# A change to a kernel

A Trainium2 kernel in Tile for eight cores. Each change is traced through the code before it is run; then its result is given, and at the end why.

## The inputs

From the reference program:

~~~python
kernel_name = 'mk_sandwich_d1_jaxref_r4_9dda8c'
~~~

The reference program's inputs, by name, type and shape, before any split over the cores:

~~~text
L0_attn_x: bfloat16 [1, 4096, 256]
L0_attn_ln1_g: bfloat16 [256]
L0_attn_ln1_b: bfloat16 [256]
L0_attn_ln2_g: bfloat16 [256]
L0_attn_ln2_b: bfloat16 [256]
L0_attn_att_mix_k: bfloat16 [1, 1, 256]
L0_attn_att_mix_v: bfloat16 [1, 1, 256]
L0_attn_att_mix_r: bfloat16 [1, 1, 256]
L0_attn_time_decay: bfloat16 [256]
L0_attn_time_first: bfloat16 [256]
L0_attn_Wk: bfloat16 [256, 256]
L0_attn_Wv: bfloat16 [256, 256]
L0_attn_Wr: bfloat16 [256, 256]
L0_attn_Wo: bfloat16 [256, 256]
L0_attn_ffn_mix_k: bfloat16 [1, 1, 256]
L0_attn_ffn_mix_r: bfloat16 [1, 1, 256]
L0_attn_Wk_ffn: bfloat16 [1024, 256]
L0_attn_Wr_ffn: bfloat16 [256, 256]
L0_attn_Wv_ffn: bfloat16 [256, 1024]
L0_ffn_w1s: bfloat16 [256, 1024]
L0_ffn_w2s: bfloat16 [256, 1024]
L0_ffn_w3s: bfloat16 [1024, 256]
L0_ffn_W1: bfloat16 [8, 256, 1024]
L0_ffn_W2: bfloat16 [8, 256, 1024]
L0_ffn_W3: bfloat16 [8, 1024, 256]
L0_ffn_Wg: bfloat16 [256, 8]
~~~

## The kernel

This version passes the check below. Parts that the changes do not touch are left out, as marked.

~~~python
import numpy as np
import ml_dtypes
import concourse.bass as bass
import concourse.tile as tile
from concourse import mybir
from concourse.libnrt import PhysicalAddress, get_dma_mask_from_physical, logical_to_physical_core_id
F32 = mybir.dt.float32
BF16 = mybir.dt.bfloat16
FP16 = mybir.dt.float16
AF = mybir.ActivationFunctionType
OP = mybir.AluOpType
AX = mybir.AxisListType
NCORES = 8
T = 512
C = 256
FF = 1024
NE = 8
CAP = 96
SL = NE * CAP
ST = CAP + 1
BIG = 1.0e30
def input_shard_spec():
    return {}
def _tables():
    tab = np.zeros((NCORES, 24), np.float32)
    for c in range(NCORES):
        for r in range(NCORES):
            tab[c, r] = 512.0 * (c - 1 - r) if r < c else 0.0
            tab[c, 8 + r] = 0.0 if r < c else -BIG
        m = 1.0 if c > 0 else 0.0
        tab[c, 16] = m
        tab[c, 17] = (m - 1.0) * BIG
    cf = np.zeros((128, 513 + 32 + 32 + 8 + 32), np.float32)
    cf[:, 0:513] = np.arange(513, dtype=np.float32)[None]
    cf[:, 513:545] = np.tile(np.arange(8, dtype=np.float32) * ST, 4)[None]
    cf[:, 545:577] = np.tile(8.0 - np.arange(8, dtype=np.float32), 4)[None]
# ... lines 37 to 45 left out
    ch = np.zeros((128, SL + 256), np.float16)
# ... lines 47 to 50 left out
def kernel(tc, ins, outs):
    nc = tc.nc
    ET = mybir.EngineType
    FB_ENG = (ET.Activation, ET.PE, ET.DVE, ET.SP, ET.Pool)
    SKIP = "a count of 512 tokens"
    nc.scalar.preload_act_table_set("natural_log_exp_and_others")
    I = {k.replace("L0_", "").replace("attn_", ""): v[tuple(slice(None) for _ in v.shape)] for k, v in ins.items()}
# ... lines 58 to 60 left out
    V, S, G, PE = nc.vector, nc.scalar, nc.gpsimd, nc.tensor
    SYNC = mybir.DependencyInfo(mybir.DependencyClass.Sync, mybir.DependencyReason.DATA)
    NOSYNC = mybir.DependencyInfo(mybir.DependencyClass.NoSync, mybir.DependencyReason.DATA)
# ... lines 64 to 68 left out
    d_ch = nc.inline_tensor(chn, name="chn")
    pid = nc.sync.partition_id()
    from contextlib import ExitStack
    with ExitStack() as es:
        cst = es.enter_context(tc.sbuf_pool(name="cst", bufs=1))
        wts = es.enter_context(tc.sbuf_pool(name="wts", bufs=1))
        act = es.enter_context(tc.sbuf_pool(name="act", bufs=1))
        es1 = ExitStack()
        p1 = es1.enter_context(tc.sbuf_pool(name="p1", bufs=1))
        esA = ExitStack()
        raww = esA.enter_context(tc.sbuf_pool(name="raww", bufs=1))
        def t(shape, dt=F32, name=None, pool=cst, **k):
            return pool.tile(shape, dt, name=name, **k)
        xb = t([128, 4, C], BF16, "xb")
        nc.sync.dma_start(out=xb[:], in_=xin[bass.ds(pid * T, T), :].rearrange("(i p) c -> p i c", p=128))
        prA = t([5, C], BF16, "prA")
        prB = t([6, C], BF16, "prB")
        for n, k in enumerate(["att_mix_k", "att_mix_v", "ln1_g", "ln1_b", "att_mix_r"]):
            nc.gpsimd.dma_start(out=prA[n:n + 1, :], in_=I[k].flatten().unsqueeze(0))
        raw = {}
        cb = t([128, 386], BF16, "cb")
        nc.scalar.dma_start(out=cb[:], in_=d_cb[:])
        for n in ["Wk", "Wv", "Wr"]:
# ... lines 92 to 96 left out
        idb, trib, oneb, anti = cb[:, 0:128], cb[:, 128:256], cb[:, 256:384], cb[0:2, 384:386]
        tab = t([128, 24], F32, "tab")
        nc.sync.dma_start(out=tab[:], in_=d_tab[bass.ds(pid, 1), :].squeeze(0).partition_broadcast(128))
        for n, k in enumerate(["time_decay", "time_first", "ln2_g", "ln2_b", "ffn_mix_k", "ffn_mix_r"]):
            nc.gpsimd.dma_start(out=prB[n:n + 1, :], in_=I[k].flatten().unsqueeze(0))
# ... lines 102 to 105 left out
        for n in ["Wo", "Wr_ffn"]:
            raw[n] = t([128, 2, C], BF16, "raw" + n, raww)
            nc.sync.dma_start(out=raw[n][:], in_=I[n].rearrange("(h p) c -> p h c", p=128))
        raw["Wk_ffn"] = t([128, 8, C], BF16, "rawWkf", p1)
        nc.sync.dma_start(out=raw["Wk_ffn"][:], in_=I["Wk_ffn"].rearrange("(h p) c -> p h c", p=128))
        raw["Wv_ffn"] = t([128, 2, FF], BF16, "rawWvf", p1)
        nc.sync.dma_start(out=raw["Wv_ffn"][:], in_=I["Wv_ffn"].rearrange("(h p) c -> p h c", p=128))
        wg = t([128, 2, NE], BF16, "wg")
        nc.sync.dma_start(out=wg[:], in_=I["ffn_Wg"].rearrange("(h p) e -> p h e", p=128))
        ch = t([128, SL + 256], FP16, "ch")
        nc.sync.dma_start(out=ch[:], in_=d_ch[:])
# ... lines 117 to 122 left out
        def loadw(e, pool, after=None):
            a = t([128, 2, FF], BF16, f"w1_{e}", pool)
            b = t([128, 2, FF], BF16, f"w2_{e}", pool)
            c = t([128, 8, C], BF16, f"w3_{e}", pool)
            s1 = I["ffn_w1s"] if e == 0 else I["ffn_W1"][e - 1]
            s2 = I["ffn_w2s"] if e == 0 else I["ffn_W2"][e - 1]
            s3 = I["ffn_w3s"] if e == 0 else I["ffn_W3"][e - 1]
            for d in (nc.sync.dma_start(out=a[:], in_=s1.rearrange("(h p) f -> p h f", p=128)),
                      nc.sync.dma_start(out=b[:], in_=s2.rearrange("(h p) f -> p h f", p=128)),
                      nc.sync.dma_start(out=c[:], in_=s3.rearrange("(h p) c -> p h c", p=128))):
                if after is not None:
                    tc.add_manual_dep(d.ins, after.ins.name, SYNC, reason="the exchange goes first")
            w1.append(a); w2.append(b); w3.append(c)
        for e in range(2):
            loadw(e, wts)
        neghalf = t([128, 8], F32, "neghalf")
        V.memset(neghalf[:], -0.5)
        epsc = t([128, 4], F32, "epsc")
# ... lines 141 to 143 left out
        x0 = t([128, 4, C], F32, "x0", p1)
        x0h = t([1, C], F32, "x0h", p1)
        x1 = t([128, 4, C], F32, "x1", p1)
        x1h = t([1, C], F32, "x1h", p1)
        with es1:
# ... lines 149 to 151 left out
            warm = t([128, 512], BF16, "warm", wk)
            V.memset(warm[:], 0.0)
            wps = ps1.tile([128, 512], F32, name="wps", tag="pj", bufs=4)
            def keep_warm(n, after=None):
                for _ in range(n):
                    m = PE.matmul(wps[:], lhsT=warm[:, 0:128], rhs=warm[:], start=True, stop=True, skip_group_check=True)
                    if after is not None:
                        tc.add_manual_dep(m.ins, after.ins.name, SYNC, reason="keeps the PE clock up")
# ... lines 160 to 163 left out
            def P(n, h):
                return prm[:, h, n:n + 1]
            def params(src, n0, n):
                p = ps1.tile([128, 512], BF16, name="pp_ps", tag="tr", bufs=3)
                for h in range(2):
                    PE.transpose(p[:, h * 16:h * 16 + n], src[:, h * 128:(h + 1) * 128], idb[0:n, 0:n])
                V.tensor_copy(prm[:, :, n0:n0 + n], p[:, 0:32].rearrange("p (h n) -> p h n", h=2)[:, :, 0:n])
                V.tensor_scalar(omx[:, :, n0:n0 + n], prm[:, :, n0:n0 + n], -1.0, 1.0, OP.mult, OP.add)
            WA, WB = {}, {}
            def transw(n, eng=None):
                p = ps1.tile([128, 2, C], BF16, name="wtp", tag="tr", bufs=3)
                for cc in range(2):
                    for dd in range(2):
                        PE.transpose(p[:, cc, dd * 128:(dd + 1) * 128], raw[n][:, dd, cc * 128:(cc + 1) * 128], idb)
                w = t([128, 2, C], BF16, "T" + n, p1)
                if eng is V:
                    V.tensor_copy(w[:], p[:])
                else:
                    S.copy(w[:], p[:])
                return w
            def mixw(w, n, mixn):
                a = t([128, 2, C], BF16, "A" + n, p1)
                b = t([128, 2, C], BF16, "B" + n, p1)
                for cc in range(2):
                    V.tensor_scalar(a[:, cc, :], w[:, cc, :], prm[:, cc, mixn:mixn + 1], None, OP.mult)
                    V.tensor_scalar(b[:, cc, :], w[:, cc, :], omx[:, cc, mixn:mixn + 1], None, OP.mult)
                return a, b
            TW = {n: transw(n) for n in ("Wk", "Wv")}
# ... lines 192 to 208 left out
            params(prA, 0, 5)
# ... lines 210 to 216 left out
            tails = ps1.tile([128, 16], F32, name="tails", tag="tail")
            for h in range(2):
                p = ps1.tile([128, 512], BF16, name="xnTp", tag="tr", bufs=3)
# ... lines 220 to 232 left out
            params(prB, TD, 6)
# ... lines 234 to 238 left out
            V.tensor_scalar(u60[:], prm[:, :, TF], -1.0, 40.0, OP.mult, OP.add)
# ... lines 240 to 242 left out
            def proj(n, h, tcol):
                p = ps1.tile([128, 512], F32, name="pj", tag="pj", bufs=4)
                ds_ = slice(h * 128, (h + 1) * 128)
                k = 0
                for W, off in ((WA[n], 2), (WB[n], 1)):
                    for cc in range(2):
                        PE.matmul(p[:], lhsT=W[:, cc, ds_], rhs=xnT[:, cc, off:off + 512], start=k == 0, stop=k == 3)
                        k += 1
                k = 0
                for W, off in ((WA[n], 1), (WB[n], 0)):
                    for cc in range(2):
                        PE.matmul(tails[:, tcol:tcol + 1], lhsT=W[:, cc, ds_], rhs=xnT[:, cc, off:off + 1], start=k == 0, stop=k == 3, skip_group_check=True)
                        k += 1
                return p
# ... lines 257 to 267 left out
            V.memset(ppS[:, :, 0:1], -BIG)
            V.memset(abS[:, :, :, 0:1], 0.0)
            st6 = t([128, 6], F32, "st6", wk)
            d0s = []
            for h in range(2):
                w = wdec[:, h:h + 1]
                V.tensor_tensor_scan(ppS[:, h, 1:513], w.to_broadcast([128, 512]), kS[:, h, 0:512], -BIG, OP.add, OP.max)
                d0 = t([128, 513], F32, "d0", tmp)
                V.tensor_tensor(d0[:], kS[:, h, :], ppS[:, h, :], OP.subtract)
                m1 = t([128, 513], F32, "m1", tmp)
                m2 = t([128, 513], F32, "m2", tmp)
                ek = t([128, 513], BF16, "ek", tmp)
                S.activation(m1[:, 0:512], d0[:, 0:512], AF.Relu, scale=-1.0, bias=w)
                S.activation(ek[:, 0:512], m1[:, 0:512], AF.Exp, scale=-1.0)
                S.activation(m2[:, 0:512], d0[:, 0:512], AF.Relu, bias=ewp[:, h:h + 1])
                S.activation(m2[:, 0:512], m2[:, 0:512], AF.Exp, scale=-1.0)
                d0s.append((d0, m1, m2, ek, t([128, 513], BF16, "ekv", tmp)))
            for h in range(2):
                d0, m1, m2, ek, ekv = d0s[h]
                V.tensor_tensor(ekv[:, 0:512], ek[:, 0:512], vS[:, h, 0:512], OP.mult)
                V.tensor_tensor_scan(bbS[:, h, 1:513], m2[:, 0:512], ek[:, 0:512], 0.0, OP.mult, OP.add)
                V.tensor_tensor_scan(aaS[:, h, 1:513], m2[:, 0:512], ekv[:, 0:512], 0.0, OP.mult, OP.add)
# ... lines 290 to 292 left out
            stp = ps1.tile([6, 128], F32, name="stp", tag="tail")
# ... lines 294 to 299 left out
            WA["Wr"], WB["Wr"] = mixw(transw("Wr", V), "Wr", MR)
            wj = t([128, 2, 513], F32, "wj", wk)
            wco = t([128, 2, 8], F32, "wco", wk)
            for h in range(2):
                G.tensor_scalar(wj[:, h, :], iotaj, wdec[:, h:h + 1], None, OP.mult)
                V.scalar_tensor_tensor(wco[:, h, :], tab[:, 0:8], wdec[:, h:h + 1], tab[:, 8:16], OP.mult, OP.add)
            for i in range(4):
# ... lines 307 to 310 left out
                G.tensor_scalar(x0[:, i, :], xb[:, i, :], mv[:, i, 0:1], rs0[:, i:i + 1], OP.subtract, OP.mult)
# ... lines 312 to 316 left out
            yl, qs, sr = [], [], []
            for h in range(2):
                d0, m3, ld, ed, num = d0s[h]
                V.tensor_scalar(m3[:], d0[:], u60[:, h:h + 1], None, OP.min)
                S.activation(ed[:], m3[:], AF.Exp, bias=P(TF, h))
# ... lines 322 to 325 left out
                S.activation(ld[:], den[:], AF.Ln)
                rd = den
                S.activation(rd[:], ld[:], AF.Exp, scale=-1.0)
                q = d0
                G.tensor_tensor(q[:], wj[:, h, :], ld[:], OP.add)
# ... lines 331 to 334 left out
                y_ = t([128, 513], BF16, "yl", tmp)
                V.tensor_tensor(y_[:], num[:], rd[:], OP.mult)
                yl.append(y_); qs.append(q); sr.append(s_)
            WoT = transw("Wo", V)
            WA["Wr_ffn"], WB["Wr_ffn"] = mixw(transw("Wr_ffn", V), "Wr_ffn", FR)
            wgs = ps1.tile([128, NE], F32, name="wgs", tag="tail")
# ... lines 341 to 345 left out
            evT = ps1.tile([128, 8, 6], F32, name="evT", tag="tail")
# ... lines 347 to 349 left out
            Et = t([128, 2, 8], F32, "Et", wk)
            got = V.tensor_tensor(Et[:], ev4[:, 2], wco[:], OP.add)
# ... lines 352 to 355 left out
            for h in range(2):
                V.tensor_scalar(qs[h][:], qs[h][:], Pm[:, h:h + 1], 43.0, OP.subtract, OP.min)
            V.tensor_tensor(Et[:], Et[:], Pm[:].unsqueeze(2).to_broadcast([128, 2, 8]), OP.subtract)
            S.activation(Et[:], Et[:], AF.Exp)
            GAB = t([128, 2, 2, 8], F32, "GAB", wk)
            for s in range(2):
                V.tensor_tensor(GAB[:, s], ev4[:, s], Et[:], OP.mult)
            AB0 = t([128, 2, 2], F32, "AB0", wk)
            V.tensor_reduce(AB0[:], GAB[:], axis=AX.X, op=OP.add)
            rw = t([128, 2, 513], BF16, "rw", p1)
            tts = []
            for h in range(2):
                te = d0s[h][3]
                S.activation(te[:], qs[h][:], AF.Exp)
                tts.append(te)
            for h in range(2):
                S.activation(qs[h][:], tts[h][:], AF.Ln, bias=AB0[:, 1, h:h + 1])
            for h in range(2):
                V.tensor_tensor(yl[h][:], yl[h][:], tts[h][:], OP.mult)
                V.tensor_scalar(yl[h][:], yl[h][:], AB0[:, 0, h:h + 1], None, OP.add)
                V.tensor_tensor(yl[h][:], yl[h][:], sr[h][:], OP.mult)
                g_ = d0s[h][4]
                S.activation(g_[:], qs[h][:], AF.Exp, scale=-1.0)
                V.tensor_tensor(rw[:, h, :], yl[h][:], g_[:], OP.mult)
# ... lines 380 to 391 left out
            for i in (0, 1, -1, 2, 3):
                n = 1 if i < 0 else 128
                p = ps1.tile([n, C], F32, name="ao", tag="pj", bufs=4)
                js = slice(0, 1) if i < 0 else slice(1 + i * 128, 1 + (i + 1) * 128)
                for d in range(2):
                    PE.matmul(p[:], lhsT=rw[:, d, js], rhs=WoT[:, d, :], start=d == 0, stop=d == 1)
                xo = x1h[:] if i < 0 else x1[:, i, :]
                xi = x0h[:] if i < 0 else x0[:, i, :]
                V.tensor_tensor(xo, xi, p[:], OP.add)
# ... lines 401 to 405 left out
                if i >= 0:
                    V.scalar_tensor_tensor(nb2[:, k:k + 1], mv2[:, k, 0:1], -1.0, rs2[:, k:k + 1], OP.mult, OP.mult)
                    pl_after.append(S.activation(xn2[:, i, :], x1[:, i, :], AF.Identity, bias=nb2[:, k:k + 1], scale=rs2[:, k:k + 1]))
                else:
                    V.tensor_scalar(xn2h[:], x1h[:], mv2[0:1, 4, 0:1], rs2[0:1, 4:5], OP.subtract, OP.mult)
            WkfT = t([128, 2, FF], BF16, "WkfT", p1)
            WvfT = t([128, 8, C], BF16, "WvfT", p1)
            for cc_ in range(2):
                for g in range(2):
                    p = ps1.tile([128, 512], BF16, name="wtp2", tag="tr", bufs=3)
# ... lines 416 to 418 left out
            for g in range(4):
                p = ps1.tile([128, 2, C], BF16, name="wtp3", tag="tr", bufs=3)
# ... lines 421 to 424 left out
            pl = S.preload_act_table_set("gelu_and_others")
            for x_ in pl_after:
                tc.add_manual_dep(pl.ins, x_.ins.name, NOSYNC, reason="table order")
# ... lines 428 to 430 left out
            for h in range(2):
                p = ps1.tile([128, 514], BF16, name="x2p", tag="tr", bufs=3)
# ... lines 433 to 436 left out
                if h == 0:
                    S.activation(x2T[:, h, 1:513], p[:, 2:514], AF.Identity, bias=P(BN2, h), scale=P(GN2, h))
                    S.activation(x2T[:, h, 0:1], p[:, 0:1], AF.Identity, bias=P(BN2, h), scale=P(GN2, h))
                else:
                    V.tensor_scalar(x2T[:, h, 1:513], p[:, 2:514], P(GN2, h), P(BN2, h), OP.mult, OP.add)
                    V.tensor_scalar(x2T[:, h, 0:1], p[:, 0:1], P(GN2, h), P(BN2, h), OP.mult, OP.add)
# ... lines 443 to 448 left out
            for f in range(8):
                p = ps1.tile([128, 512], F32, name="kf", tag="pj", bufs=4)
# ... lines 451 to 455 left out
            ths = []
            for i in range(4):
                p = ps1.tile([128, C], F32, name="rr", tag="tr", bufs=3)
# ... lines 459 to 464 left out
                S.activation(th[:], p[:], AF.Tanh, scale=0.5)
                ths.append(th)
            x2 = t([128, 4, C], F32, "x2", wk)
# ... lines 468 to 471 left out
            X = t([128, 4, C], F32, "X", act)
            hi = t([128, 4, C], BF16, "hi", act)
            hiT = t([128, 2, 512], BF16, "hiT", act)
            XT = t([128, 2, 512], F32, "XT", wk)
            lg = ps1.tile([128, 4, NE], F32, name="lg", tag="tail")
            def norm(src, k):
                V.bn_stats(st3[:, k, :], src)
                V.bn_aggr(mv3[:, k, :], st3[:, k, :])
                G.tensor_scalar(rs3[:, k:k + 1], mv3[:, k, 1:2], 1e-5, None, OP.add)
                G.tensor_tensor(rs3[:, k:k + 1], rs3[:, k:k + 1], neghalf[:, 0:1], OP.pow)
                G.tensor_scalar(nb3[:, k:k + 1], mv3[:, k, 0:1], -1.0, None, OP.mult)
                G.tensor_tensor(nb3[:, k:k + 1], nb3[:, k:k + 1], rs3[:, k:k + 1], OP.mult)
            kvps = []
            for i in range(4):
                p2 = ps1.tile([128, C], F32, name="kvp", tag="pj", bufs=4)
                for f in range(8):
                    PE.matmul(p2[:], lhsT=kfT[:, f, i * 128:(i + 1) * 128], rhs=WvfT[:, f, :], start=f == 0, stop=f == 7)
                kvps.append(p2)
            for i in range(4):
                p2, th = kvps[i], ths[i]
                V.scalar_tensor_tensor(th[:], th[:], 1.0, p2[:], OP.add, OP.mult)
                V.scalar_tensor_tensor(x2[:, i, :], th[:], 0.5, x1[:, i, :], OP.mult, OP.add)
                norm(x2[:, i, :], i)
                S.activation(x2[:, i, :], x2[:, i, :], AF.Identity, bias=nb3[:, i:i + 1], scale=rs3[:, i:i + 1])
                V.tensor_tensor(X[:, i, :], x2[:, i, :], xb[:, i, :], OP.add)
                px = ps1.tile([128, 2, 128], F32, name="xtp", tag="tr", bufs=3)
# ... lines 498 to 503 left out
                S.activation(hi[:, i, :], X[:, i, :], AF.Identity, bias=nb3[:, 4 + i:5 + i], scale=rs3[:, 4 + i:5 + i])
                ph = ps1.tile([128, 2, 128], BF16, name="hlp", tag="tr", bufs=3)
                for h in range(2):
                    PE.transpose(ph[:, h, :], hi[:, i, h * 128:(h + 1) * 128], idb)
                V.tensor_copy(hiT[:, :, i * 128:(i + 1) * 128], ph[:])
# ... lines 509 to 516 left out
            cum = ps1.tile([128, 5, NE], F32, name="cum", tag="tail")
# ... lines 518 to 528 left out
        with ExitStack() as es2:
# ... lines 530 to 534 left out
            yps = [ps2.tile([128, 2, C], F32, name=f"y{i}") for i in range(2)]
            def yt(i):
                return yps[i // 2][:, i % 2, :]
            hs_ = t([128, 8, 512], BF16, "hsh", mo)
            for f in range(8):
                p1 = ps2.tile([128, 512], F32, name="h1", tag="h", bufs=4)
                p2 = ps2.tile([128, 512], F32, name="h2", tag="h", bufs=4)
# ... lines 542 to 547 left out
            def dense_overflow(ev):
# ... lines 549 to 552 left out
                for f in range(8):
                    p1 = ps2.tile([128, 512], F32, name="o1", tag="h", bufs=4)
                    p2 = ps2.tile([128, 512], F32, name="o2", tag="h", bufs=4)
# ... lines 556 to 571 left out
            srp = ps2.tile([128, 512], F32, name="srp", tag="ms")
# ... lines 573 to 575 left out
            PT = t([128, NE, 512], BF16, "PT", mo)
# ... lines 577 to 579 left out
            HSL = SL // 2
            for h in range(2):
                for z in range(2):
                    p = ps2.tile([128, HSL], F32, name="gp", tag="h", bufs=4)
# ... lines 584 to 593 left out
            for e in range(NE):
# ... lines 595 to 598 left out
                for g in range(2):
                    p1 = ps2.tile([128, 4, CAP], F32, name="e1", tag="h", bufs=4)
                    p2 = ps2.tile([128, 4, CAP], F32, name="e2", tag="h", bufs=4)
# ... lines 602 to 607 left out
                    S.activation(g1[:], p1[:], AF.Gelu)
                    V.tensor_tensor(he[:, g * 4:(g + 1) * 4, :], g1[:], p2[:], OP.mult)
                p = ps2.tile([128, C], F32, name="yep", tag="ms")
# ... lines 611 to 625 left out
            S.preload_act_table_set("natural_log_exp_and_others")
            fin = t([128, 4, C], BF16, "fin", mo)
            orr = out.rearrange("(r i p) c -> p r i c", r=8, p=128)
            for i in range(4):
# ... lines 630 to 634 left out
                V.scalar_tensor_tensor(nb[:], mv5[:, i, 0:1], -1.0, rs5[:, i:i + 1], OP.mult, OP.mult)
# ... lines 636 to 651 left out
~~~

## The check

Each version is built for the chip and then run in the instruction-level simulator with its race detector on. The run must end, and the outputs must be finite and agree with the reference within bounds. A version can fail by a data race, a semaphore race, a deadlock, NaN or inf, wrong values, a read of memory that it has not written, or a refusal by the build. The simulator fills memory that was never written with NaN and refuses most reads of bytes that still belong to an earlier tile. Tile gives a tile its slot at its first write; tiles of one tag take their slots in the order in which the code first writes them, while other ready work may be reordered; a deadlock over slots is found when the kernel is built. The race detector takes semaphore waits and drains, with what follows from them, as order. Queue order serves between TensorE's matmuls and transposes, except in the row-tile case below; on another engine it does not order a compute instruction's write after an earlier compute instruction's read, whatever the distance. It also counts as data races, when nothing orders them, two engines on one PSUM bank and 32-partition quadrant, reads included; two matmuls from different row tiles of one tiling mode into one bank and quadrant; and two Pool instructions in which different Q7 cores both read or both write the same 16 partitions, the cores being counted from each operand's start partition. A wait on an engine's compute instruction covers its earlier compute instructions. Most reads of SBUF or PSUM bytes last written under another tensor's name are refused, padding included.

## Change 1, to the kernel above

~~~diff
--- before.py
+++ after.py
@@ -26,7 +26,7 @@
     for c in range(NCORES):
         for r in range(NCORES):
             tab[c, r] = 512.0 * (c - 1 - r) if r < c else 0.0
-            tab[c, 8 + r] = 0.0 if r < c else -BIG
+            tab[c, 8 + r] = 0.0 if r < c else -2.0 * BIG
         m = 1.0 if c > 0 else 0.0
         tab[c, 16] = m
         tab[c, 17] = (m - 1.0) * BIG
@@ -81,14 +81,14 @@
             return pool.tile(shape, dt, name=name, **k)
         xb = t([128, 4, C], BF16, "xb")
         nc.sync.dma_start(out=xb[:], in_=xin[bass.ds(pid * T, T), :].rearrange("(i p) c -> p i c", p=128))
-        prA = t([5, C], BF16, "prA")
-        prB = t([6, C], BF16, "prB")
-        for n, k in enumerate(["att_mix_k", "att_mix_v", "ln1_g", "ln1_b", "att_mix_r"]):
-            nc.gpsimd.dma_start(out=prA[n:n + 1, :], in_=I[k].flatten().unsqueeze(0))
+        prA = t([7, C], BF16, "prA")
+        prB = t([4, C], BF16, "prB")
+        for n, k in enumerate(["att_mix_k", "att_mix_v", "ln1_g", "ln1_b", "att_mix_r", "time_decay", "time_first"]):
+            (nc.gpsimd if n < 5 else nc.scalar).dma_start(out=prA[n:n + 1, :], in_=I[k].flatten().unsqueeze(0))
         raw = {}
         cb = t([128, 386], BF16, "cb")
         nc.scalar.dma_start(out=cb[:], in_=d_cb[:])
-        for n in ["Wk", "Wv", "Wr"]:
+        for n in ["Wk", "Wv"]:
             raw[n] = t([128, 2, C], BF16, "raw" + n, raww)
             nc.scalar.dma_start(out=raw[n][:], in_=I[n].rearrange("(h p) c -> p h c", p=128))
         xh = t([2, C], BF16, "xh")
@@ -97,23 +97,12 @@
         idb, trib, oneb, anti = cb[:, 0:128], cb[:, 128:256], cb[:, 256:384], cb[0:2, 384:386]
         tab = t([128, 24], F32, "tab")
         nc.sync.dma_start(out=tab[:], in_=d_tab[bass.ds(pid, 1), :].squeeze(0).partition_broadcast(128))
-        for n, k in enumerate(["time_decay", "time_first", "ln2_g", "ln2_b", "ffn_mix_k", "ffn_mix_r"]):
-            nc.gpsimd.dma_start(out=prB[n:n + 1, :], in_=I[k].flatten().unsqueeze(0))
         idf = t([128, 128], F32, "idf")
         nc.sync.dma_start(out=idf[:], in_=d_idf[:])
         cf = t([128, 617], F32, "cf")
         nc.sync.dma_start(out=cf[:], in_=d_cf[:])
-        for n in ["Wo", "Wr_ffn"]:
-            raw[n] = t([128, 2, C], BF16, "raw" + n, raww)
-            nc.sync.dma_start(out=raw[n][:], in_=I[n].rearrange("(h p) c -> p h c", p=128))
-        raw["Wk_ffn"] = t([128, 8, C], BF16, "rawWkf", p1)
-        nc.sync.dma_start(out=raw["Wk_ffn"][:], in_=I["Wk_ffn"].rearrange("(h p) c -> p h c", p=128))
-        raw["Wv_ffn"] = t([128, 2, FF], BF16, "rawWvf", p1)
-        nc.sync.dma_start(out=raw["Wv_ffn"][:], in_=I["Wv_ffn"].rearrange("(h p) c -> p h c", p=128))
+        ch = t([128, SL + 256], FP16, "ch")
         wg = t([128, 2, NE], BF16, "wg")
-        nc.sync.dma_start(out=wg[:], in_=I["ffn_Wg"].rearrange("(h p) e -> p h e", p=128))
-        ch = t([128, SL + 256], FP16, "ch")
-        nc.sync.dma_start(out=ch[:], in_=d_ch[:])
         iotaj = cf[:, 0:513]
         ectab, wt8, slotid, ovid = cf[:, 513:545], cf[:, 545:577], cf[:, 577:585], cf[:, 585:593]
         iotaS, idh, oneh = ch[:, 0:SL], ch[:, SL:SL + 128], ch[:, SL + 128:SL + 256]
@@ -133,10 +122,6 @@
                 if after is not None:
                     tc.add_manual_dep(d.ins, after.ins.name, SYNC, reason="the exchange goes first")
             w1.append(a); w2.append(b); w3.append(c)
-        for e in range(2):
-            loadw(e, wts)
-        neghalf = t([128, 8], F32, "neghalf")
-        V.memset(neghalf[:], -0.5)
         epsc = t([128, 4], F32, "epsc")
         V.memset(epsc[:, 0:1], 1e-5)
         V.memset(epsc[:, 1:2], 1e-10)
@@ -144,7 +129,8 @@
         x0 = t([128, 4, C], F32, "x0", p1)
         x0h = t([1, C], F32, "x0h", p1)
         x1 = t([128, 4, C], F32, "x1", p1)
-        x1h = t([1, C], F32, "x1h", p1)
+        x0hh = t([1, C], BF16, "x0hh", p1)
+        x0hl = t([1, C], BF16, "x0hl", p1)
         with es1:
             ps1 = es1.enter_context(tc.psum_pool(name="ps1", bufs=1))
             wk = esA.enter_context(tc.sbuf_pool(name="wk", bufs=1))
@@ -167,8 +153,9 @@
                 p = ps1.tile([128, 512], BF16, name="pp_ps", tag="tr", bufs=3)
                 for h in range(2):
                     PE.transpose(p[:, h * 16:h * 16 + n], src[:, h * 128:(h + 1) * 128], idb[0:n, 0:n])
-                V.tensor_copy(prm[:, :, n0:n0 + n], p[:, 0:32].rearrange("p (h n) -> p h n", h=2)[:, :, 0:n])
+                ev = V.tensor_copy(prm[:, :, n0:n0 + n], p[:, 0:32].rearrange("p (h n) -> p h n", h=2)[:, :, 0:n])
                 V.tensor_scalar(omx[:, :, n0:n0 + n], prm[:, :, n0:n0 + n], -1.0, 1.0, OP.mult, OP.add)
+                return ev
             WA, WB = {}, {}
             def transw(n, eng=None):
                 p = ps1.tile([128, 2, C], BF16, name="wtp", tag="tr", bufs=3)
@@ -206,7 +193,22 @@
             V.scalar_tensor_tensor(nb1[:], mv[:, 0:4, 0], -1.0, rs1[:, 0:4], OP.mult, OP.mult)
             S.activation(lnv[:, 4:5], mv[:, 4, 1:2], AF.Ln, bias=epsc[:, 1:2], scale=1.0 + 1e-5)
             S.activation(rs1[:, 4:5], lnv[:, 4:5], AF.Exp, scale=-0.5)
-            params(prA, 0, 5)
+            first = params(prA, 0, 7)
+            def later(d, after=first):
+                tc.add_manual_dep(d.ins, after.ins.name, SYNC, reason="small loads go first")
+            for n in ["Wr", "Wo", "Wr_ffn"]:
+                raw[n] = t([128, 2, C], BF16, "raw" + n, raww)
+                later(nc.sync.dma_start(out=raw[n][:], in_=I[n].rearrange("(h p) c -> p h c", p=128)))
+            for n, k in enumerate(["ln2_g", "ln2_b", "ffn_mix_k", "ffn_mix_r"]):
+                later(nc.sync.dma_start(out=prB[n:n + 1, :], in_=I[k].flatten().unsqueeze(0)))
+            later(nc.sync.dma_start(out=wg[:], in_=I["ffn_Wg"].rearrange("(h p) e -> p h e", p=128)))
+            raw["Wk_ffn"] = t([128, 8, C], BF16, "rawWkf", p1)
+            later(nc.sync.dma_start(out=raw["Wk_ffn"][:], in_=I["Wk_ffn"].rearrange("(h p) c -> p h c", p=128)))
+            raw["Wv_ffn"] = t([128, 2, FF], BF16, "rawWvf", p1)
+            later(nc.sync.dma_start(out=raw["Wv_ffn"][:], in_=I["Wv_ffn"].rearrange("(h p) c -> p h c", p=128)))
+            later(nc.sync.dma_start(out=ch[:], in_=d_ch[:]))
+            for e in range(2):
+                loadw(e, wts, first)
             xn = t([128, 4, C], BF16, "xn", wk)
             xnh = t([2, C], BF16, "xnh", wk)
             for i in (0, 1, 2):
@@ -230,13 +232,12 @@
             V.tensor_scalar(xnT[:, :, 0:2], xnT[:, :, 0:2], tab[:, 16:17], None, OP.mult)
             for n, m in [("Wk", MK), ("Wv", MV)]:
                 WA[n], WB[n] = mixw(TW[n], n, m)
-            params(prB, TD, 6)
             ewp = t([128, 2], F32, "ewp")
             wdec = t([128, 2], F32, "wdec")
             u60 = t([128, 2], F32, "u60")
             S.activation(ewp[:], prm[:, :, TD], AF.Exp)
             V.tensor_scalar(wdec[:], ewp[:], -1.0, None, OP.mult)
-            V.tensor_scalar(u60[:], prm[:, :, TF], -1.0, 40.0, OP.mult, OP.add)
+            V.tensor_scalar(u60[:], prm[:, :, TF], -1.0, 20.0, OP.mult, OP.add)
             kS = t([128, 2, 513], F32, "kS", wk)
             vS = t([128, 2, 513], BF16, "vS", wk)
             rS = t([128, 2, 513], F32, "rS", wk)
@@ -265,28 +266,26 @@
             ppS = t([128, 2, 513], F32, "ppS", wk)
             abS = t([128, 2, 2, 513], BF16, "abS", wk)
             aaS, bbS = abS[:, 0], abS[:, 1]
-            V.memset(ppS[:, :, 0:1], -BIG)
             V.memset(abS[:, :, :, 0:1], 0.0)
             st6 = t([128, 6], F32, "st6", wk)
+            V.tensor_copy(ppS[:, :, 0:1], kS[:, :, 0:1])
             d0s = []
             for h in range(2):
                 w = wdec[:, h:h + 1]
-                V.tensor_tensor_scan(ppS[:, h, 1:513], w.to_broadcast([128, 512]), kS[:, h, 0:512], -BIG, OP.add, OP.max)
-                d0 = t([128, 513], F32, "d0", tmp)
-                V.tensor_tensor(d0[:], kS[:, h, :], ppS[:, h, :], OP.subtract)
-                m1 = t([128, 513], F32, "m1", tmp)
-                m2 = t([128, 513], F32, "m2", tmp)
+                V.tensor_tensor_scan(ppS[:, h, 1:513], w.to_broadcast([128, 512]), kS[:, h, 0:512], kS[:, h, 0:1], OP.add, OP.max)
+                za = t([128, 513], F32, "za", tmp)
+                zb = t([128, 513], F32, "zb", tmp)
                 ek = t([128, 513], BF16, "ek", tmp)
-                S.activation(m1[:, 0:512], d0[:, 0:512], AF.Relu, scale=-1.0, bias=w)
-                S.activation(ek[:, 0:512], m1[:, 0:512], AF.Exp, scale=-1.0)
-                S.activation(m2[:, 0:512], d0[:, 0:512], AF.Relu, bias=ewp[:, h:h + 1])
-                S.activation(m2[:, 0:512], m2[:, 0:512], AF.Exp, scale=-1.0)
-                d0s.append((d0, m1, m2, ek, t([128, 513], BF16, "ekv", tmp)))
-            for h in range(2):
-                d0, m1, m2, ek, ekv = d0s[h]
+                G.tensor_tensor(zb[:, 0:512], ppS[:, h, 0:512], ppS[:, h, 1:513], OP.subtract)
+                V.tensor_tensor(za[:, 0:512], kS[:, h, 0:512], ppS[:, h, 1:513], OP.subtract)
+                S.activation(ek[:, 0:512], za[:, 0:512], AF.Exp)
+                S.activation(zb[:, 0:512], zb[:, 0:512], AF.Exp, bias=w)
+                d0s.append((t([128, 513], F32, "d0", tmp), za, zb, ek, t([128, 513], BF16, "ekv", tmp)))
+            for h in range(2):
+                d0, za, r1, ek, ekv = d0s[h]
                 V.tensor_tensor(ekv[:, 0:512], ek[:, 0:512], vS[:, h, 0:512], OP.mult)
-                V.tensor_tensor_scan(bbS[:, h, 1:513], m2[:, 0:512], ek[:, 0:512], 0.0, OP.mult, OP.add)
-                V.tensor_tensor_scan(aaS[:, h, 1:513], m2[:, 0:512], ekv[:, 0:512], 0.0, OP.mult, OP.add)
+                V.tensor_tensor_scan(bbS[:, h, 1:513], r1[:, 0:512], ek[:, 0:512], 0.0, OP.mult, OP.add)
+                V.tensor_tensor_scan(aaS[:, h, 1:513], r1[:, 0:512], ekv[:, 0:512], 0.0, OP.mult, OP.add)
                 if h == 0:
                     V.tensor_copy(st6[:, 4:6], ppS[:, :, 512])
             V.tensor_copy(st6[:, 0:4].rearrange("p (s h) -> p s h", s=2), abS[:, :, :, 512])
@@ -297,9 +296,12 @@
                 (recv,) = cc.sems
                 inc = cc.remote_dma_broadcast_einops(every[:], mine[:], remote_sem=recv, repeat="R p f -> S p R f")
                 cc.wait_inc(recv, inc, acquire=[every[:]])
+            params(prB, GN2, 4)
             WA["Wr"], WB["Wr"] = mixw(transw("Wr", V), "Wr", MR)
             wj = t([128, 2, 513], F32, "wj", wk)
             wco = t([128, 2, 8], F32, "wco", wk)
+            Et = t([128, 2, 9], F32, "Et", wk)
+            V.memset(Et[:, :, 8:9], -BIG)
             for h in range(2):
                 G.tensor_scalar(wj[:, h, :], iotaj, wdec[:, h:h + 1], None, OP.mult)
                 V.scalar_tensor_tensor(wco[:, h, :], tab[:, 0:8], wdec[:, h:h + 1], tab[:, 8:16], OP.mult, OP.add)
@@ -308,33 +310,29 @@
                     S.activation(lnv[:, 5:10], mv[:, :, 1], AF.Ln, bias=epsc[:, 0:1])
                     S.activation(rs0[:], lnv[:, 5:10], AF.Exp, scale=-0.5)
                     V.tensor_scalar(x0h[:], xh[0:1, :], mv[0:1, 4, 0:1], rs0[0:1, 4:5], OP.subtract, OP.mult)
+                    G.tensor_copy(x0hh[:], x0h[:])
+                    G.tensor_tensor(x0hl[:], x0h[:], x0hh[:], OP.subtract)
                 G.tensor_scalar(x0[:, i, :], xb[:, i, :], mv[:, i, 0:1], rs0[:, i:i + 1], OP.subtract, OP.mult)
             for h in range(2):
                 G.tensor_tensor(wj[:, h, :], ppS[:, h, :], wj[:, h, :], OP.subtract)
                 p = proj("Wr", h, 4 + h)
                 V.tensor_scalar(rS[:, h, 1:513], p[:], -43.0, None, OP.max)
                 V.tensor_scalar(rS[:, h, 0:1], tails[:, 4 + h:5 + h], -43.0, None, OP.max)
-            yl, qs, sr = [], [], []
-            for h in range(2):
-                d0, m3, ld, ed, num = d0s[h]
-                V.tensor_scalar(m3[:], d0[:], u60[:, h:h + 1], None, OP.min)
-                S.activation(ed[:], m3[:], AF.Exp, bias=P(TF, h))
+            nums, dens, sr = [], [], []
+            for h in range(2):
+                d0, ld, r1, ed, num = d0s[h]
+                G.tensor_tensor(d0[:], kS[:, h, :], ppS[:, h, :], OP.subtract)
+                V.tensor_scalar(d0[:], d0[:], u60[:, h:h + 1], None, OP.min)
+                S.activation(ed[:], d0[:], AF.Exp, bias=P(TF, h))
                 den = t([128, 513], BF16, "den", tmp)
                 V.tensor_tensor(num[:], ed[:], vS[:, h, :], OP.mult)
                 V.tensor_tensor(num[:], num[:], aaS[:, h, :], OP.add)
                 V.tensor_tensor(den[:], ed[:], bbS[:, h, :], OP.add)
-                S.activation(ld[:], den[:], AF.Ln)
-                rd = den
-                S.activation(rd[:], ld[:], AF.Exp, scale=-1.0)
-                q = d0
-                G.tensor_tensor(q[:], wj[:, h, :], ld[:], OP.add)
                 s_ = t([128, 513], BF16, "sr", tmp)
                 S.activation(rS[:, h, :], rS[:, h, :], AF.Exp, scale=-1.0)
                 S.activation(rS[:, h, :], rS[:, h, :], AF.Ln, bias=1.0)
                 S.activation(s_[:], rS[:, h, :], AF.Exp, scale=-1.0)
-                y_ = t([128, 513], BF16, "yl", tmp)
-                V.tensor_tensor(y_[:], num[:], rd[:], OP.mult)
-                yl.append(y_); qs.append(q); sr.append(s_)
+                nums.append(num); dens.append(den); sr.append(s_)
             WoT = transw("Wo", V)
             WA["Wr_ffn"], WB["Wr_ffn"] = mixw(transw("Wr_ffn", V), "Wr_ffn", FR)
             wgs = ps1.tile([128, NE], F32, name="wgs", tag="tail")
@@ -347,36 +345,33 @@
             for r in range(8):
                 PE.transpose(evT[:, r, :], every[:, r, :], idf[0:6, 0:6])
             ev4 = evT[:].rearrange("p r (s h) -> p s h r", h=2)
-            Et = t([128, 2, 8], F32, "Et", wk)
-            got = V.tensor_tensor(Et[:], ev4[:, 2], wco[:], OP.add)
+            got = V.tensor_tensor(Et[:, :, 0:8], ev4[:, 2], wco[:], OP.add)
             for e in range(2, 7):
                 loadw(e, wts, got)
             Pm = t([128, 2], F32, "Pm", wk)
             V.tensor_reduce(Pm[:], Et[:], axis=AX.X, op=OP.max)
-            for h in range(2):
-                V.tensor_scalar(qs[h][:], qs[h][:], Pm[:, h:h + 1], 43.0, OP.subtract, OP.min)
-            V.tensor_tensor(Et[:], Et[:], Pm[:].unsqueeze(2).to_broadcast([128, 2, 8]), OP.subtract)
-            S.activation(Et[:], Et[:], AF.Exp)
+            V.tensor_tensor(Et[:, :, 0:8], Et[:, :, 0:8], Pm[:].unsqueeze(2).to_broadcast([128, 2, 8]), OP.subtract)
+            S.activation(Et[:, :, 0:8], Et[:, :, 0:8], AF.Exp)
+            rw = t([128, 2, 513], BF16, "rw", p1)
+            for h in range(2):
+                V.tensor_scalar(wj[:, h, :], wj[:, h, :], Pm[:, h:h + 1], 22.0, OP.subtract, OP.min)
+                S.activation(d0s[h][3][:], wj[:, h, :], AF.Exp)
             GAB = t([128, 2, 2, 8], F32, "GAB", wk)
             for s in range(2):
-                V.tensor_tensor(GAB[:, s], ev4[:, s], Et[:], OP.mult)
+                V.tensor_tensor(GAB[:, s], ev4[:, s], Et[:, :, 0:8], OP.mult)
             AB0 = t([128, 2, 2], F32, "AB0", wk)
             V.tensor_reduce(AB0[:], GAB[:], axis=AX.X, op=OP.add)
-            rw = t([128, 2, 513], BF16, "rw", p1)
-            tts = []
-            for h in range(2):
-                te = d0s[h][3]
-                S.activation(te[:], qs[h][:], AF.Exp)
-                tts.append(te)
-            for h in range(2):
-                S.activation(qs[h][:], tts[h][:], AF.Ln, bias=AB0[:, 1, h:h + 1])
-            for h in range(2):
-                V.tensor_tensor(yl[h][:], yl[h][:], tts[h][:], OP.mult)
-                V.tensor_scalar(yl[h][:], yl[h][:], AB0[:, 0, h:h + 1], None, OP.add)
-                V.tensor_tensor(yl[h][:], yl[h][:], sr[h][:], OP.mult)
-                g_ = d0s[h][4]
-                S.activation(g_[:], qs[h][:], AF.Exp, scale=-1.0)
-                V.tensor_tensor(rw[:, h, :], yl[h][:], g_[:], OP.mult)
+            for h in range(2):
+                E_ = d0s[h][3]
+                V.tensor_tensor(dens[h][:], dens[h][:], E_[:], OP.mult)
+                S.activation(wj[:, h, :], dens[h][:], AF.Ln, bias=AB0[:, 1, h:h + 1])
+                V.tensor_tensor(nums[h][:], nums[h][:], E_[:], OP.mult)
+                V.tensor_scalar(nums[h][:], nums[h][:], AB0[:, 0, h:h + 1], None, OP.add)
+                V.tensor_tensor(nums[h][:], nums[h][:], sr[h][:], OP.mult)
+            for h in range(2):
+                S.activation(dens[h][:], wj[:, h, :], AF.Exp, scale=-1.0)
+                last = V.tensor_tensor(rw[:, h, :], nums[h][:], dens[h][:], OP.mult)
+            keep_warm(4, last)
             esA.close()
             wk = es1.enter_context(tc.sbuf_pool(name="wk2", bufs=1))
             tmp = es1.enter_context(tc.sbuf_pool(name="tmp2", bufs=2))
@@ -394,20 +389,25 @@
                 p = ps1.tile([n, C], F32, name="ao", tag="pj", bufs=4)
                 js = slice(0, 1) if i < 0 else slice(1 + i * 128, 1 + (i + 1) * 128)
                 for d in range(2):
-                    PE.matmul(p[:], lhsT=rw[:, d, js], rhs=WoT[:, d, :], start=d == 0, stop=d == 1)
-                xo = x1h[:] if i < 0 else x1[:, i, :]
-                xi = x0h[:] if i < 0 else x0[:, i, :]
-                V.tensor_tensor(xo, xi, p[:], OP.add)
+                    PE.matmul(p[:], lhsT=rw[:, d, js], rhs=WoT[:, d, :], start=d == 0, stop=d == 1 and i >= 0)
+                if i < 0:
+                    for part in (x0hh, x0hl):
+                        PE.matmul(p[:], lhsT=oneb[0:1, 0:1], rhs=part[:], start=False, stop=part is x0hl)
+                    xo = p[:]
+                else:
+                    xo = x1[:, i, :]
+                    add = V.tensor_tensor(xo, x0[:, i, :], p[:], OP.add)
+                    keep_warm(3, add)
                 k = 4 if i < 0 else i
                 V.bn_stats(st2[0:n, k, :], xo)
                 V.bn_aggr(mv2[0:n, k, :], st2[0:n, k, :])
                 S.activation(ln2v[0:n, k:k + 1], mv2[0:n, k, 1:2], AF.Ln, bias=epsc[0:n, 0:1])
                 pl_after.append(S.activation(rs2[0:n, k:k + 1], ln2v[0:n, k:k + 1], AF.Exp, scale=-0.5))
+                V.scalar_tensor_tensor(nb2[0:n, k:k + 1], mv2[0:n, k, 0:1], -1.0, rs2[0:n, k:k + 1], OP.mult, OP.mult)
                 if i >= 0:
-                    V.scalar_tensor_tensor(nb2[:, k:k + 1], mv2[:, k, 0:1], -1.0, rs2[:, k:k + 1], OP.mult, OP.mult)
                     pl_after.append(S.activation(xn2[:, i, :], x1[:, i, :], AF.Identity, bias=nb2[:, k:k + 1], scale=rs2[:, k:k + 1]))
                 else:
-                    V.tensor_scalar(xn2h[:], x1h[:], mv2[0:1, 4, 0:1], rs2[0:1, 4:5], OP.subtract, OP.mult)
+                    pl_after.append(S.activation(xn2h[:], p[:], AF.Identity, bias=nb2[0:1, 4:5], scale=rs2[0:1, 4:5]))
             WkfT = t([128, 2, FF], BF16, "WkfT", p1)
             WvfT = t([128, 8, C], BF16, "WvfT", p1)
             for cc_ in range(2):
@@ -422,9 +422,12 @@
                     for dd in range(2):
                         PE.transpose(p[:, f, dd * 128:(dd + 1) * 128], raw["Wv_ffn"][:, dd, (g * 2 + f) * 128:(g * 2 + f + 1) * 128], idb)
                 S.copy(WvfT[:, g * 2:(g + 1) * 2, :], p[:])
-            pl = S.preload_act_table_set("gelu_and_others")
-            for x_ in pl_after:
-                tc.add_manual_dep(pl.ins, x_.ins.name, NOSYNC, reason="table order")
+            def table(name, after):
+                pl = S.preload_act_table_set(name)
+                for x_ in after:
+                    tc.add_manual_dep(pl.ins, x_.ins.name, NOSYNC, reason="table order")
+                return pl
+            table("gelu_and_others", pl_after)
             x2T = t([128, 2, 513], BF16, "x2T", wk)
             xB = t([128, 2, 512], BF16, "xB", wk)
             xk2 = t([128, 2, 512], BF16, "xk2", wk)
@@ -434,12 +437,8 @@
                 PE.transpose(p[:, 0:1], xn2h[:, hs], idb[0:1, 0:1])
                 for i in range(4):
                     PE.transpose(p[:, 2 + i * 128:2 + (i + 1) * 128], xn2[:, i, hs], idb)
-                if h == 0:
-                    S.activation(x2T[:, h, 1:513], p[:, 2:514], AF.Identity, bias=P(BN2, h), scale=P(GN2, h))
-                    S.activation(x2T[:, h, 0:1], p[:, 0:1], AF.Identity, bias=P(BN2, h), scale=P(GN2, h))
-                else:
-                    V.tensor_scalar(x2T[:, h, 1:513], p[:, 2:514], P(GN2, h), P(BN2, h), OP.mult, OP.add)
-                    V.tensor_scalar(x2T[:, h, 0:1], p[:, 0:1], P(GN2, h), P(BN2, h), OP.mult, OP.add)
+                V.tensor_scalar(x2T[:, h, 1:513], p[:, 2:514], P(GN2, h), P(BN2, h), OP.mult, OP.add)
+                V.tensor_scalar(x2T[:, h, 0:1], p[:, 0:1], P(GN2, h), P(BN2, h), OP.mult, OP.add)
                 V.tensor_scalar(x2T[:, h, 0:1], x2T[:, h, 0:1], tab[:, 16:17], None, OP.mult)
             for h in range(2):
                 V.tensor_scalar(xB[:, h, :], x2T[:, h, 0:512], omx[:, h, FK:FK + 1], None, OP.mult)
@@ -453,7 +452,7 @@
                 rl = t([128, 512], BF16, "rl", tmp)
                 S.activation(rl[:], p[:], AF.Relu)
                 V.tensor_tensor(kfT[:, f, :], rl[:], rl[:], OP.mult)
-            ths = []
+            ths, tanhs = [], []
             for i in range(4):
                 p = ps1.tile([128, C], F32, name="rr", tag="tr", bufs=3)
                 k = 0
@@ -462,38 +461,39 @@
                         PE.matmul(p[:], lhsT=x2T[:, cc_, off + i * 128:off + (i + 1) * 128], rhs=W[:, cc_, :], start=k == 0, stop=k == 3)
                         k += 1
                 th = t([128, C], F32, "th", tmp, bufs=4)
-                S.activation(th[:], p[:], AF.Tanh, scale=0.5)
+                tanhs.append(S.activation(th[:], p[:], AF.Tanh, scale=0.5))
                 ths.append(th)
+            table("natural_log_exp_and_others", tanhs)
             x2 = t([128, 4, C], F32, "x2", wk)
             st3 = t([128, 8, 6], F32, "st3", wk)
             mv3 = t([128, 8, 2], F32, "mv3", wk)
             rs3 = t([128, 8], F32, "rs3", wk)
             nb3 = t([128, 8], F32, "nb3", wk)
+            ln3 = t([128, 8], F32, "ln3", wk)
             X = t([128, 4, C], F32, "X", act)
             hi = t([128, 4, C], BF16, "hi", act)
             hiT = t([128, 2, 512], BF16, "hiT", act)
             XT = t([128, 2, 512], F32, "XT", wk)
             lg = ps1.tile([128, 4, NE], F32, name="lg", tag="tail")
+            lastx = []
             def norm(src, k):
                 V.bn_stats(st3[:, k, :], src)
                 V.bn_aggr(mv3[:, k, :], st3[:, k, :])
-                G.tensor_scalar(rs3[:, k:k + 1], mv3[:, k, 1:2], 1e-5, None, OP.add)
-                G.tensor_tensor(rs3[:, k:k + 1], rs3[:, k:k + 1], neghalf[:, 0:1], OP.pow)
-                G.tensor_scalar(nb3[:, k:k + 1], mv3[:, k, 0:1], -1.0, None, OP.mult)
-                G.tensor_tensor(nb3[:, k:k + 1], nb3[:, k:k + 1], rs3[:, k:k + 1], OP.mult)
+                S.activation(ln3[:, k:k + 1], mv3[:, k, 1:2], AF.Ln, bias=epsc[:, 0:1])
+                lastx.append(S.activation(rs3[:, k:k + 1], ln3[:, k:k + 1], AF.Exp, scale=-0.5))
             kvps = []
             for i in range(4):
                 p2 = ps1.tile([128, C], F32, name="kvp", tag="pj", bufs=4)
                 for f in range(8):
                     PE.matmul(p2[:], lhsT=kfT[:, f, i * 128:(i + 1) * 128], rhs=WvfT[:, f, :], start=f == 0, stop=f == 7)
                 kvps.append(p2)
+            wdep = []
             for i in range(4):
                 p2, th = kvps[i], ths[i]
                 V.scalar_tensor_tensor(th[:], th[:], 1.0, p2[:], OP.add, OP.mult)
-                V.scalar_tensor_tensor(x2[:, i, :], th[:], 0.5, x1[:, i, :], OP.mult, OP.add)
+                wdep.append(V.scalar_tensor_tensor(x2[:, i, :], th[:], 0.5, x1[:, i, :], OP.mult, OP.add))
                 norm(x2[:, i, :], i)
-                S.activation(x2[:, i, :], x2[:, i, :], AF.Identity, bias=nb3[:, i:i + 1], scale=rs3[:, i:i + 1])
-                V.tensor_tensor(X[:, i, :], x2[:, i, :], xb[:, i, :], OP.add)
+                wdep.append(V.scalar_tensor_tensor(X[:, i, :], x2[:, i, :], rs3[:, i:i + 1], xb[:, i, :], OP.mult, OP.add))
                 px = ps1.tile([128, 2, 128], F32, name="xtp", tag="tr", bufs=3)
                 for h in range(2):
                     PE.transpose(px[:, h, :], X[:, i, h * 128:(h + 1) * 128], idf[:])
@@ -501,11 +501,17 @@
                 for h in range(2):
                     PE.matmul(lg[:, i, :], lhsT=XT[:, h, i * 128:(i + 1) * 128], rhs=wgc[:, h, :], start=h == 0, stop=h == 1, skip_group_check=True)
                 norm(X[:, i, :], 4 + i)
-                S.activation(hi[:, i, :], X[:, i, :], AF.Identity, bias=nb3[:, 4 + i:5 + i], scale=rs3[:, 4 + i:5 + i])
+                V.scalar_tensor_tensor(nb3[:, i:i + 1], mv3[:, 4 + i, 0:1], -1.0, rs3[:, 4 + i:5 + i], OP.mult, OP.mult)
+                S.activation(hi[:, i, :], X[:, i, :], AF.Identity, bias=nb3[:, i:i + 1], scale=rs3[:, 4 + i:5 + i])
                 ph = ps1.tile([128, 2, 128], BF16, name="hlp", tag="tr", bufs=3)
                 for h in range(2):
                     PE.transpose(ph[:, h, :], hi[:, i, h * 128:(h + 1) * 128], idb)
-                V.tensor_copy(hiT[:, :, i * 128:(i + 1) * 128], ph[:])
+                S.copy(hiT[:, :, i * 128:(i + 1) * 128], ph[:])
+            for d in wdep[1:]:
+                keep_warm(2, d)
+            table("gelu_and_others", lastx)
+            noff = t([128, 4], F32, "noff", act)
+            G.tensor_tensor(noff[:], mv3[:, 0:4, 0], rs3[:, 0:4], OP.mult)
             mx = t([128, 4], F32, "mx", wk)
             V.tensor_reduce(mx[:], lg[:], axis=AX.X, op=OP.max)
             eq = t([128, 4, NE], F32, "eq", wk)
@@ -605,7 +611,7 @@
                                 ff = (g * 4 + f) * 128
                                 PE.matmul(p[:, f, :], lhsT=w[:, h, ff:ff + 128], rhs=xg[:, h, es_], start=h == 0, stop=h == 1)
                     g1 = t([128, 4, CAP], BF16, "g1e", mt)
-                    S.activation(g1[:], p1[:], AF.Gelu)
+                    gl = S.activation(g1[:], p1[:], AF.Gelu)
                     V.tensor_tensor(he[:, g * 4:(g + 1) * 4, :], g1[:], p2[:], OP.mult)
                 p = ps2.tile([128, C], F32, name="yep", tag="ms")
                 for f in range(8):
@@ -623,7 +629,7 @@
             mv5 = t([128, 4, 2], F32, "mv5", mo)
             rs5 = t([128, 4], F32, "rs5", mo)
             ln5 = t([128, 4], F32, "ln5", mo)
-            S.preload_act_table_set("natural_log_exp_and_others")
+            table("natural_log_exp_and_others", [gl])
             fin = t([128, 4, C], BF16, "fin", mo)
             orr = out.rearrange("(r i p) c -> p r i c", r=8, p=128)
             for i in range(4):
@@ -632,7 +638,8 @@
                 S.activation(ln5[:, i:i + 1], mv5[:, i, 1:2], AF.Ln, bias=epsc[:, 0:1])
                 S.activation(rs5[:, i:i + 1], ln5[:, i:i + 1], AF.Exp, scale=-0.5)
                 nb = t([128, 1], F32, "nb", mt)
-                V.scalar_tensor_tensor(nb[:], mv5[:, i, 0:1], -1.0, rs5[:, i:i + 1], OP.mult, OP.mult)
+                V.scalar_tensor_tensor(nb[:], mv5[:, i, 0:1], rs5[:, i:i + 1], noff[:, i:i + 1], OP.mult, OP.add)
+                V.tensor_scalar(nb[:], nb[:], -1.0, None, OP.mult)
                 tt = t([128, C], F32, "tt", mt)
                 S.activation(tt[:], yt(i), AF.Identity, bias=nb[:], scale=rs5[:, i:i + 1])
                 V.tensor_tensor(fin[:, i, :], tt[:], X[:, i, :], OP.add)
~~~

### Trace

1. Hunks in order.
 - Mask entry in `tab` becomes -2e30.
 - `prA` grows to 7 rows and `prB` shrinks to 4; two row loads move to the scalar queue.
 - The `Wr`, `Wo`, `Wr_ffn`, FFN, `wg`, `ch` and `loadw(0..1)` loads move behind `first`.
 - `neghalf` and `x1h` go; `x0hh` and `x0hl` come.
 - `params` returns its copy.
 - `u60` cap is 20.
 - The WKV scan starts from `kS[:, h, 0:1]`; tags `m1`, `m2`, `yl` are replaced by `za`, `zb`.
 - `Et` has 9 columns; the merge is rewritten.
 - `keep_warm` is called at three new places.
 - The halo row stays in PSUM.
 - `table` helper; `norm` on ScalarE; `X` without the mean term; `noff`; `nb` in the tail.

2. Parameters. `params(prA, 0, 7)` fills columns 0..6 and `params(prB, GN2, 4)` the next four. The old load order put time_decay and time_first first in `prB`, so the column sequence is unchanged. `P(TF, h)` is read after `first`. In each transpose, 7 bf16 columns are written at offset 0 or 16; the Trainium skill's PSUM page says an odd count zeroes the following half-word, which is column 7 or 23. The copy reads only `[:, :, 0:n]`. Closed.

3. Late loads. Can `later` form a cycle with `first`? `first` needs `prA` (gpsimd and scalar queues) and `cb` (scalar). None of the sync loads placed behind `first` feeds it. `transw("Wr", V)` comes after the load of `raw["Wr"]` in the code, and `params(prB, ...)` after the `prB` loads. Closed.

4. Scan on core 0. If the hidden mask line leaves the halo k at about -1e30 (column 17 of `tab`), `ppS[0]` = -1e30 and `pp1 = max(w - 1e30, -1e30)` = -1e30. Then `za` = 0, `ek` = 1, and the halo enters `aaS` and `bbS` at j = 1. At the next trip `zb` = -1e30 - k1, whose Exp is 0, so it is dropped. At j = 1 the cap gives `ed` = e^20 against that 1, which is negligible. A middle trip has either `za` = 0 or `zb + w` = 0, so `bbS` is at least 1. Closed for NaN and values.

5. Merge. Core 0: eight entries near -2e30 and column 8 at -1e30, so `Pm` = -1e30 and Exp gives 0; `AB0` = 0. `wj - Pm` is 0 at j = 0 and 1, and 22 after. The denominator is at most about e^20 * e^22 = 1.7e18 and never 0. On other cores the term r = 0 gives a finite `Pm`, and `AB0[:, 1]` is at least about 1. Unwritten column 512 of `za` and `zb` is not read: `r1[:, 0:512]`. `d0` is now first written in the later loop over its whole width. Closed.

6. Halo row. `p` `[1, C]` takes two K=128 matmuls and then two K=1 matmuls with `start=False`, the last one stopping. The group opens with `start=True` on the same quadrant and columns, so the later ones accumulate. The two K=1 matmuls share one row tile, and the K=128 ones are of another tiling mode. `x0hh + x0hl` restores `x0h` to about 16 bits, given that `oneb` holds ones. `nb2[0:1, 4:5]` needs a fifth column; its declaration is left out, so nothing is concluded. Uses of `neghalf` in unprinted lines are equally open.

7. Norm and tail. `X` now exceeds the old value by mean*rs. LayerNorm of `X` does not see a per-token constant. The router uses `wgc`, built in left-out lines; with centred columns it does not either. The tail gives -(mean*rs5 + noff), which takes the offset out. `noff` reads SBUF only, legal for Pool. Closed apart from `wgc`.

8. PSUM slots. `wps` is a tile of tag `pj` with `bufs=4`; the new calls keep it alive until after `wdep[7]`. Four `kvp` tiles then have three slots. Does `kvp` 3 deadlock? It waits for `kvp` 0, whose reader is `V.scalar_tensor_tensor(th[:], th[:], 1.0, p2[:], ...)` at i = 0. That reader needs `ths[0]` and `kvp` 0 alone. Slot 0 frees, and `kvp` 3 goes on. `ao` and `kf` cycle through three slots in the same way. Closed.

9. SBUF side of the same calls. `keep_warm` reads `lhsT=warm[:, 0:128], rhs=warm[:]`. `warm` comes from `wk`, and the diff context shows `wk = esA.enter_context(tc.sbuf_pool(name="wk", bufs=1))`. `keep_warm(4, last)` stands before `esA.close()`, so it is sound. `keep_warm(3, add)` stands after it, and `keep_warm(2, d)` over `wdep[1:]` much later. In between, `wk2` and `tmp2` are opened in the space that `esA` gave up. No printed line binds `warm` again.

10. What does the late read do? A tile's release depends on all of its accessors. The last accessors of `warm` wait by SYNC on `wdep[1..7]`: the writes of `x2` and `X`. Those need `st3`, `mv3` and `rs3`, and before them `x2T`, `xk2` and `kfT`, largely tiles of the second `wk` or `tmp`. A `wk2` tile over the bytes of `warm` must wait for the release of `warm`; the release waits for `keep_warm(2, wdep[7])`; that waits for work needing the `wk2` tile. This is a cycle, and a scheduler that assigns slots finds no ready instruction. Were the release cut at `esA.close()`, the matmul would read another tile's bytes, a failure of class G.

11. Could the addresses miss each other? `wk2` holds `x2` and `XT` (4 KiB per partition each) among many others, and `warm` is 1 KiB early in the freed `wk`. An overlap is likely, but neither the addresses nor lines 383 to 391 are printed, so a rebinding of `warm` there cannot be ruled out.

12. Weighing. The arithmetic, parameter moves, PSUM groups and `pj` slots hold on the printed lines. The one serious fault is the use of `warm` after its pool is closed. With the release dependent on all accessors, it ties the reuse of that space to its own results. The forecast is a deadlock found at the build; a read of another tile's bytes is second, and a pass remains possible.

Verdict before the run: it deadlocks (chance of passing: 36 in 100).

### Result

The version deadlocked.

~~~text
concourse.bass_interp.DeadlockException: Deadlock detected!
Core 0, ins I-562, BassTilePoolBoundary (release boundary of pool wk) from kernel.py::375 deadlocked waiting for instruction I-948, InstMatmult from kernel.py::143 to complete in instruction I-562
Core 0, ins I-562, BassTilePoolBoundary (release boundary of pool wk) from kernel.py::375 deadlocked waiting for instruction I-936, InstMatmult from kernel.py::143 to complete in instruction I-562
Core 0, ins I-562, BassTilePoolBoundary (release boundary of pool wk) from kernels/tile_own_fa7b2
~~~

## Trying a fix

Step 10 found this fault. I-562, the boundary of pool `wk` (kernel.py::375), waits for matmuls I-948 and I-936 of line 143, likely `keep_warm`'s, which read `warm` after `esA.close()`. The third line is cut. `warm` needs a pool that outlives every call; `p1` closes with `es1`.

~~~diff
--- before.py
+++ after.py
@@ -136,5 +136,5 @@
             wk = esA.enter_context(tc.sbuf_pool(name="wk", bufs=1))
             tmp = esA.enter_context(tc.sbuf_pool(name="tmp", bufs=2))
-            warm = t([128, 512], BF16, "warm", wk)
+            warm = t([128, 512], BF16, "warm", p1)
             V.memset(warm[:], 0.0)
             wps = ps1.tile([128, 512], F32, name="wps", tag="pj", bufs=4)
~~~

With `warm` in `p1`, the boundary of `wk` has no late matmul to wait for, while `p1` and `ps1` stay open through the last `keep_warm(2, d)`. The new risk is 1 KiB per partition beside `wk2` and `tmp2`, likely affordable because the first `wk`, `tmp` and `raww` hold more. The three rotating `pj` slots still move. Races, the table order and numerical bounds were hidden by the deadlock and remain the main doubt. Chance of passing: 82 in 100.

The patched version passed the check.

The run confirms that moving `warm` to `p1` cures the deadlock and that no other fault stopped the version; it was not run on a chip. The calls of `keep_warm` stay, and no order is added. The space argument guessed at left-out lines; the run shows only that the pools fit, with `warm` holding 1 KiB per partition until `es1` closes. `wps` still holds one of the four `pj` slots, which this check accepts.

## Why change 1 failed

The message gives the rule: the release boundary of a pool waits for the accessors of its tiles, wherever the code places them. If such an accessor waits by SYNC for work in a pool opened in the freed space with the default `reuse_waits="pool"`, the boundary waits on itself. Only the first wait is in the message; the rest is read from the code. Before the change no printed call of `keep_warm` followed `esA.close()`.

On a chip. The build stops while the instructions are being ordered, so no program exists and nothing reaches a chip.

The trace in hindsight. Steps 9 and 10 decided it: `warm` read after its pool closes, and matmuls held by SYNC behind work that needs `wk2`.

Step 10 argues from a tile lying "over the bytes of `warm`". The message shows the boundary of the whole pool waiting, so the overlap that step 11 calls "likely" was not needed. Its doubt about a rebinding of `warm` is settled too, since the pool's boundary waits for matmuls of the later part and moving the one tile removes the deadlock.

Recounted: seven `wdep` entries are used; `x2` and `XT` take 4 KiB per partition each and `warm` 1 KiB.

Step 8 on the `pj` slots agrees with the code, and the patched version passes with `wps` still in that tag. Steps 6 and 7 left the width of `nb2`, other uses of `neghalf`, and `wgc` to unseen lines; the patch touches none of these, and the patched version passes.

To carry over. When a change adds calls to a helper after a pool is closed, check which pool owns each tile the helper reads; if the call also waits for work in a pool opened afterwards, the release of the closed pool can wait on itself.
